# A change to a kernel

A Trainium2 kernel in Tile for eight cores. Each change is traced through the code before it is run; then its result is given, and at the end why.

## The reference

~~~python
import numpy as np
import jax
import jax.numpy as jnp
def _softmax(x, axis=-1):
    return jax.nn.softmax(x, axis=axis)
def _gelu(x):
    return jax.nn.gelu(x, approximate=True)
def _silu(x):
    return jax.nn.silu(x)
def _sigmoid(x):
    return jax.nn.sigmoid(x)
def _layernorm(x, axis=-1, eps=1e-05):
    m = jnp.mean(x, axis=axis, keepdims=True)
    v = jnp.var(x, axis=axis, keepdims=True)
    return (x - m) / jnp.sqrt(v + eps)
def _scatter_add(tgt, idx, src, axis=0):
    return tgt.at[idx].add(src)
def _segment_sum(src, seg, n):
    return jax.ops.segment_sum(src, seg, n)
kernel_name = 'mk_adj_preln_d2_adj_r2_287347'
def setup_float32(seed: int=0):
    np.random.seed(seed)
    _w = jnp.asarray
    def _rec_inputs():
        import jax
        import jax.numpy as jnp
        _gk = jax.random.key(0)
        x = -0.0005207 + 1.001 * jax.random.normal(jax.random.fold_in(_gk, 1), (4096, 128), jnp.float32)
        _w = (1.0 + jnp.arange(4096, dtype=jnp.float32)) ** (-0.5)
        _w = _w / _w.mean()
        _pij = jnp.clip(0.000488281 * _w[:, None] * _w[None, :], 0.0, 1.0)
        _a = jax.random.uniform(jax.random.fold_in(_gk, 2), (4096, 4096)) < _pij
        _af = _a.astype(jnp.float32)
        adj = _af
        return (x, adj)
    x, adj = _rec_inputs()
    def _L0_gnn_setup():
        import jax, jax.numpy as jnp
        import numpy as np
        NEG_INF = -9000000000000000.0
        NEG_SLOPE = 0.2
        key = jax.random.key(0)
        k1, k2, k3, k4 = jax.random.split(key, 4)
        N, d_in, d_out = (4096, 128, 128)
        x = jax.random.normal(k1, (N, d_in), dtype=jnp.float32)
        adj = jax.random.randint(k2, (N, N), 0, 2).astype(jnp.float32)
        W = jax.random.normal(k3, (d_in, d_out), dtype=jnp.float32) * (1.0 / np.sqrt(d_in))
        a = jax.random.normal(k4, (2 * d_out,), dtype=jnp.float32) * (1.0 / np.sqrt(2 * d_out))
        return {'x': x, 'adj': adj, 'W': W, 'a': a}
    _L0_gnn_all = _L0_gnn_setup()
    _L0_gnn_in = {k: v for k, v in _L0_gnn_all.items() if k in ('W', 'a')}
    del _L0_gnn_all
    def _L1_gnn_setup():
        import jax, jax.numpy as jnp
        import numpy as np
        N = 4096
        D = 128
        CUTOFF = 1.0
        MU = 1.0
        SIGMA = 0.5
        def sensitivity(r, mu, sigma):
            return jnp.exp(-(1.0 / r - 1.0 / mu) ** 2 / (2.0 * sigma * sigma))
        key = jax.random.key(0)
        k_z, k_d, k_w = jax.random.split(key, 3)
        z = jax.random.normal(k_z, (N, D), dtype=jnp.float32)
        dist_matrix = jax.random.uniform(k_d, (N, N), dtype=jnp.float32) * 2.0 + 0.05
        W = jax.random.normal(k_w, (D, D), dtype=jnp.float32)
        B = jnp.zeros((D,), dtype=jnp.float32)
        return {'z': z, 'dist_matrix': dist_matrix, 'W': W, 'B': B}
    _L1_gnn_all = _L1_gnn_setup()
    _L1_gnn_in = {k: v for k, v in _L1_gnn_all.items() if k in ('W', 'B')}
    del _L1_gnn_all
    return {'x': x, 'adj': adj, 'L0_gnn_W': _L0_gnn_in['W'], 'L0_gnn_a': _L0_gnn_in['a'], 'L1_gnn_W': _L1_gnn_in['W'], 'L1_gnn_B': _L1_gnn_in['B']}
def reference_float32(x, adj, L0_gnn_W, L0_gnn_a, L1_gnn_W, L1_gnn_B):
    import jax
    import jax.numpy as jnp
    def _L0_gnn_ref(x, adj, W, a):
        import jax, jax.numpy as jnp
        import numpy as np
        NEG_INF = -9000000000000000.0
        NEG_SLOPE = 0.2
        d_out = W.shape[1]
        Wh = x @ W
        e_src = Wh @ a[:d_out]
        e_dst = Wh @ a[d_out:]
        e = jax.nn.leaky_relu(e_src[:, None] + e_dst[None, :], NEG_SLOPE)
        N = Wh.shape[0]
        mask = (adj > 0) | jnp.eye(N, dtype=bool)
        e = jnp.where(mask, e, NEG_INF)
        alpha = jax.nn.softmax(e, axis=1)
        h = alpha @ Wh
        return h
    def _L1_gnn_ref(z, dist_matrix, W, B):
        import jax, jax.numpy as jnp
        import numpy as np
        N = 4096
        D = 128
        CUTOFF = 1.0
        MU = 1.0
        SIGMA = 0.5
        def sensitivity(r, mu, sigma):
            return jnp.exp(-(1.0 / r - 1.0 / mu) ** 2 / (2.0 * sigma * sigma))
        msg = z @ W + B
        sens = sensitivity(dist_matrix, MU, SIGMA)
        weights = jnp.where(dist_matrix < CUTOFF, sens, 0.0)
        return weights @ msg
    h = jnp.maximum(_layernorm(x, axis=-1), 0.0)
    x = x + _L0_gnn_ref(h, adj, L0_gnn_W, L0_gnn_a)
    h = jnp.maximum(_layernorm(x, axis=-1), 0.0)
    x = x + _L1_gnn_ref(h, adj, L1_gnn_W, L1_gnn_B)
    return x
_drawn_inputs = setup_float32
def setup_float32(seed=0):
    import zlib
    import numpy as np
    out = dict(_drawn_inputs(seed))
    spreads = {'L1_gnn_B': (0.0, 0.1)}
    factors = {}
    for name, (base, spread) in spreads.items():
        noise = np.random.default_rng([zlib.crc32(name.encode()), seed]).standard_normal(out[name].shape)
        drawn = base * np.exp(spread * noise) if base else spread * noise
        out[name] = jnp.asarray(drawn.astype(out[name].dtype))
    for name, factor in factors.items():
        out[name] = (out[name] * factor).astype(out[name].dtype)
    return out
def setup_inputs():
    return {k: jnp.asarray(v).astype(jnp.bfloat16) for k, v in setup_float32(0).items()}
def reference(**inputs):
    out = reference_float32(**{k: v.astype(jnp.float32) for k, v in inputs.items()})
    return jax.tree.map(lambda v: v.astype(jnp.bfloat16), out)
~~~

## The kernel

This version passes the check below.

~~~python
import math
from concourse import bass, mybir
from concourse.libnrt import PhysicalAddress, get_dma_mask_from_physical, logical_to_physical_core_id
BF = mybir.dt.bfloat16
F32 = mybir.dt.float32
F16 = mybir.dt.float16
I16 = mybir.dt.int16
I32 = mybir.dt.int32
ALU = mybir.AluOpType
ACT = mybir.ActivationFunctionType
ENG = mybir.EngineType
RG = [list(range(8))]
CORES = ("core_a", "core_b", "hbm")
EPS = 1e-5
NEG10 = -14080
PAY = 130
BOUND = 30.0
F_MAX = math.exp(40.0)
GUARD = (ENG.DVE, ENG.PE, ENG.Pool)
HEAT, WARM = 9, 4
NEWT_CLAMP, NEWT_C, NEWT_S = -14976, 8.53125, 0.05505395
DERF = math.sqrt(math.pi) / 2
LN_EXP_SET = 6
def input_shard_spec():
    return {"x": (CORES, None), "adj": (CORES, None)}
def after(tc, ins, dep):
    tc.add_manual_dep(
        ins.ins, dep.ins.name,
        mybir.DependencyInfo(mybir.DependencyClass.Sync, mybir.DependencyReason.DATA), reason="dma order",
    )
def kernel(tc, ins, outs):
    nc = tc.nc
    x, adj, W0, a0, W1, B1 = (ins[k] for k in ("x", "adj", "L0_gnn_W", "L0_gnn_a", "L1_gnn_W", "L1_gnn_B"))
    out = outs[0]
    pid = nc.sync.partition_id()
    with (
        tc.sbuf_pool(name="const", bufs=1) as cp,
        tc.sbuf_pool(name="big", bufs=1) as bp,
        tc.sbuf_pool(name="work", bufs=3) as gp,
        tc.sbuf_pool(name="guard", bufs=1) as fp,
        tc.psum_pool(name="tr", bufs=1) as trp,
        tc.psum_pool(name="acc", bufs=1) as accp,
        tc.manual_schedule(engines={ENG.DVE, ENG.Activation, ENG.PE, ENG.SP, ENG.Pool}),
    ):
        x_sb = cp.tile([128, 4, 128], BF, name="x_sb")
        nc.sync.dma_start(out=x_sb[:], in_=x[:, :].rearrange("(p b) d -> p b d", b=4))
        w0_sb = cp.tile([128, 128], BF, name="w0_sb")
        nc.scalar.dma_start(out=w0_sb[:], in_=W0[:, :])
        a_bc = cp.tile([128, 256], BF, name="a_bc")
        nc.sync.dma_start(out=a_bc[:], in_=a0[:].unsqueeze(0).to_broadcast([128, 256]))
        nc.scalar.add_instruction(
            mybir.InstLoadActFuncSet(
                name=nc.get_next_instruction_name(), act_func_set_id=LN_EXP_SET, engine=ENG.Activation, ins=[], outs=[]
            )
        )
        adj_sb = bp.tile([128, 8, 4, 512], BF, name="adj_sb")
        adj_v = adj[:, :].rearrange("(p b) (c j) -> c p b j", b=4, c=8)
        for c in range(3):
            nc.sync.dma_start(out=adj_sb[:, c], in_=adj_v[c])
        ident = cp.tile([128, 128], BF, name="ident")
        nc.gpsimd.memset(ident[:], 0.0)
        nc.gpsimd.affine_select(
            out=ident[:], in_=ident[:], compare_op=ALU.not_equal, fill=1.0, base=0,
            pattern=[[-1, 128]], channel_multiplier=1,
        )
        mhalf = cp.tile([128, 4], F32, name="mhalf")
        nc.vector.memset(mhalf[:], -0.5)
        ones = cp.tile([128, 128], BF, name="ones")
        nc.vector.memset(ones[:], 1.0)
        ones4 = cp.tile([128, 512], BF, name="ones4")
        nc.vector.memset(ones4[:], 1.0)
        junk_ps = accp.tile([128, 512], F32, name="acc1")
        for k in range(HEAT):
            nc.tensor.matmul(
                junk_ps[:], lhsT=ones[:], rhs=ones4[:], start=(k == 0), stop=(k == HEAT - 1)
            )
        yT = bp.tile([128, 32, 512], F16, name="yT")
        wT = yT[:].bitcast(BF)
        tn = ("trA", "trC", "trB")
        rt = {}
        def tiles(c, halves=(0, 1)):
            if c not in rt:
                rt[c] = trp.tile([128, 4, 4, 128], BF, name=tn[c % 3])
            for h in halves:
                for u in (2 * h, 2 * h + 1):
                    for ib in range(4):
                        blk = adj_sb[:, c, ib].rearrange("p (q e) -> p e q", e=4)[:, u]
                        nc.tensor.transpose(rt[c][:, u, ib], blk, ident[:])
        def ln(c, us=slice(0, 4)):
            nc.scalar.activation(
                out=yT[:, 4 * c + us.start:4 * c + us.stop].rearrange("p u i -> p (u i)"),
                in_=rt[c][:, us].rearrange("p u b i -> p (u b i)"), func=ACT.Ln, bias=1e-18,
            )
        def clip(c):
            ysl = yT[:, 4 * c:4 * c + 4]
            nc.vector.tensor_scalar(
                out=ysl.bitcast(I16), in0=ysl.bitcast(I16), scalar1=NEG10, scalar2=None, op0=ALU.min
            )
        def exp(c):
            ysl = yT[:, 4 * c:4 * c + 4]
            nc.scalar.activation(out=ysl, in_=ysl, func=ACT.Exp, scale=-1.0)
        def derf(c):
            nc.scalar.activation(
                out=wT[:, 4 * c:4 * c + 4], in_=yT[:, 4 * c:4 * c + 4],
                func=ACT.Derivative_Erf, scale=math.sqrt(2.0), bias=-math.sqrt(2.0),
            )
        ident16 = cp.tile([128, 128], F16, name="ident16")
        nc.gpsimd.tensor_copy(ident16[:], ident[:])
        nu, ne = {}, {}
        def newt_a(c):
            nu[c] = cp.tile([128, 4, 512], BF, name=f"nu{c}")
            ne[c] = cp.tile([128, 4, 512], F16, name=f"ne{c}")
            nc.vector.tensor_scalar(
                out=nu[c][:].bitcast(I16), in0=adj_sb[:, c].bitcast(I16), scalar1=-1.0, scalar2=float(NEWT_CLAMP),
                op0=ALU.mult, op1=ALU.min,
            )
            for h in range(2):
                hs = slice(2 * h, 2 * h + 2)
                nc.gpsimd.tensor_tensor(out=ne[c][:, hs], in0=adj_sb[:, c, hs], in1=nu[c][:, hs], op=ALU.mult)
        def newt_b(c):
            for h in range(2):
                e = ne[c][:, 2 * h:2 * h + 2]
                nc.gpsimd.tensor_scalar(out=e, in0=e, scalar1=1.0, scalar2=NEWT_C, op0=ALU.mult, op1=ALU.add)
                nc.gpsimd.tensor_tensor(out=e, in0=e, in1=nu[c][:, 2 * h:2 * h + 2], op=ALU.mult)
        def newt_s(c):
            for h in range(2):
                e = ne[c][:, 2 * h:2 * h + 2]
                nc.gpsimd.tensor_scalar(out=e, in0=e, scalar1=NEWT_S, scalar2=1.0, op0=ALU.mult, op1=ALU.add)
        def newt_c(c):
            v = ne[c][:].bitcast(I16)
            nc.vector.tensor_scalar(out=v, in0=v, scalar1=NEG10, scalar2=None, op0=ALU.min)
        def newt_t(c, tag):
            pt = trp.tile([128, 4, 4, 128], F16, name=tag)
            for u in range(4):
                for ib in range(4):
                    blk = ne[c][:, ib].rearrange("p (q e) -> p e q", e=4)[:, u]
                    nc.tensor.transpose(pt[:, u, ib], blk, ident16[:])
            return pt
        def newt_w(c, pt, parts=1):
            n = 4 // parts
            for k in range(0, 4, n):
                nc.scalar.activation(
                    out=wT[:, 4 * c:4 * c + 4, k * 128:(k + n) * 128],
                    in_=pt[:, :, k:k + n].rearrange("p u b i -> p u (b i)"),
                    func=ACT.Derivative_Erf, scale=math.sqrt(2.0),
                )
        st0 = cp.tile([128, 4, 6], F32, name="st0")
        mv0 = cp.tile([128, 4, 2], F32, name="mv0")
        rs0 = cp.tile([128, 4], F32, name="rs0")
        for b in range(4):
            nc.vector.bn_stats(st0[:, b], x_sb[:, b])
        for b in range(4):
            nc.vector.bn_aggr(mv0[:, b], st0[:, b])
        nc.scalar.activation(out=rs0[:], in_=mv0[:, :, 1], func=ACT.Ln, bias=EPS)
        nc.scalar.activation(out=rs0[:], in_=rs0[:], func=ACT.Exp, scale=-0.5)
        wa = cp.tile([128, 2], F32, name="wa")
        junk = cp.tile([128, 2, 128], F32, name="junk")
        for k in range(2):
            nc.vector.scalar_tensor_tensor(
                out=junk[:, k], in0=w0_sb[:], scalar=1.0, in1=a_bc[:, k * 128:(k + 1) * 128],
                op0=ALU.mult, op1=ALU.mult, accum_out=wa[:, k:k + 1],
            )
        wab = cp.tile([128, 2], BF, name="wab")
        nc.vector.tensor_copy(wab[:], wa[:])
        hn0 = cp.tile([128, 4, 128], BF, name="hn0")
        for b in range(4):
            nc.vector.tensor_scalar(
                out=hn0[:, b], in0=x_sb[:, b], scalar1=mv0[:, b, 0:1], scalar2=rs0[:, b:b + 1],
                op0=ALU.subtract, op1=ALU.mult,
            )
        wsrc = cp.tile([128, 128], BF, name="wsrc")
        nc.vector.tensor_scalar(out=wsrc[:], in0=ones[:], scalar1=wa[:, 0:1], scalar2=None, op0=ALU.mult)
        pt_sd = accp.tile([128, 512], F32, name="acc0")
        pt0 = pt_sd[:, 0:256].bitcast(BF).rearrange("p (b i) -> p b i", b=4)
        sd = pt_sd[:, 256:264].rearrange("p (b k) -> p b k", b=4)
        for b in range(4):
            nc.tensor.transpose(pt0[:, b], hn0[:, b], ident[:])
        hT = cp.tile([128, 4, 128], BF, name="hT")
        nc.vector.tensor_scalar(out=hT[:], in0=pt0, scalar1=0.0, scalar2=None, op0=ALU.max)
        for b in range(4):
            nc.tensor.matmul(sd[:, b], lhsT=hT[:, b], rhs=wab[:], start=(b == 0), stop=(b == 3))
        wh = accp.tile([128, 4, 128], F32, name="acc1")
        s_ps = trp.tile([128, 512], F32, name="trB")
        for b in range(4):
            nc.tensor.matmul(wh[:, b], lhsT=hT[:, b], rhs=w0_sb[:], start=(b == 0), stop=(b == 3))
        nc.tensor.matmul(s_ps[:], lhsT=wsrc[:], rhs=hT[:].rearrange("p b i -> p (b i)"), start=True, stop=True)
        tiles(0)
        F_exp = cp.tile([128, 4], F32, name="F_exp")
        F_own = cp.tile([128, 4], F32, name="F_own")
        d_own = cp.tile([128, 4], F32, name="d_own")
        D_bc = cp.tile([128, 512], BF, name="D_bc")
        mine = cp.tile([128, 4, PAY], BF, name="mine")
        nc.gpsimd.memset(mine[:, :, 129:130], 0.0)
        qd = cp.tile([128, 4, 2], F32, name="qd")
        nc.scalar.activation(out=qd[:, :, 0], in_=sd[:, :, 1], func=ACT.Exp, scale=0.8, bias=-0.8 * BOUND)
        nc.scalar.activation(out=qd[:, :, 1], in_=sd[:, :, 1], func=ACT.Copy)
        nc.scalar.activation(out=F_exp[:], in_=sd[:, :, 1], func=ACT.Exp, scale=0.2)
        for dst in (F_own[:], mine[:, :, 128]):
            nc.vector.tensor_scalar(
                out=dst, in0=F_exp[:], scalar1=1.0 / F_MAX, scalar2=F_MAX, op0=ALU.max, op1=ALU.min
            )
        sent = nc.vector.tensor_tensor(
            out=mine[:, :, 0:128], in0=wh[:], in1=F_own[:].unsqueeze(2).to_broadcast([128, 4, 128]), op=ALU.mult
        )
        every = cp.tile([128, 8, 4, PAY], BF, name="every")
        eqd = cp.tile([128, 8, 4, 2], F32, name="eqd")
        ev_f = every[:].rearrange("p r b f -> p r (b f)")
        eqd_f = eqd[:].rearrange("p r b f -> p r (b f)")
        with tc.collective(replica_groups=RG, shared_outs=[eqd_f, ev_f], sems=2) as cc:
            inc0 = cc.remote_dma_broadcast_einops(
                eqd_f, qd[:].rearrange("p b f -> p (b f)"), remote_sem=cc.sems[0], repeat="R p f -> S p R f"
            )
            inc1 = cc.remote_dma_broadcast_einops(
                ev_f, mine[:].rearrange("p b f -> p (b f)"), remote_sem=cc.sems[1], repeat="R p f -> S p R f"
            )
            cc.wait_inc(cc.sems[0], inc0, acquire=[eqd_f])
            cc.wait_inc(cc.sems[1], inc1, acquire=[ev_f])
        nc.scalar.activation(out=D_bc[:], in_=s_ps[:], func=ACT.Exp, scale=-0.8, bias=-0.8 * BOUND)
        nc.scalar.activation(out=d_own[:], in_=sd[:, :, 0], func=ACT.Exp, scale=-0.8, bias=-0.8 * BOUND)
        def hold(dma):
            after(tc, dma, sent)
        hold(nc.sync.dma_start(out=adj_sb[:, 3], in_=adj_v[3]))
        dgl = cp.tile([128, 4], BF, name="dgl")
        with nc.allow_non_contiguous_dma(reason="diagonal"):
            nc.sync.dma_start(
                out=dgl[:].unsqueeze(2),
                in_=bass.AP(tensor=adj.tensor if hasattr(adj, "tensor") else adj, offset=pid * 512,
                            ap=[[4 * 4096 + 4, 128], [4097, 4], [1, 1]]),
            )
        for c in range(4, 8):
            nc.sync.dma_start(out=adj_sb[:, c], in_=adj_v[c])
        w1_sb = cp.tile([128, 128], BF, name="w1_sb")
        nc.sync.dma_start(out=w1_sb[:], in_=W1[:, :])
        b_bc = cp.tile([128, 128], BF, name="b_bc")
        nc.sync.dma_start(out=b_bc[:], in_=B1[:].unsqueeze(0).to_broadcast([128, 128]))
        h2 = cp.tile([128, 4, PAY], BF, name="h2")
        nc.gpsimd.memset(h2[:, :, 128:130], 1.0)
        gq = cp.tile([128, 4], F32, name="gq")
        cd = cp.tile([128, 4], F32, name="cd")
        cdiag = cp.tile([128, 4, 128], BF, name="cdiag")
        acc = []
        gts = {}
        s_own = cp.tile([128, 4], F32, name="s_own")
        nc.scalar.activation(out=s_own[:], in_=sd[:, :, 0], func=ACT.Copy)
        ones36 = cp.tile([128, 36], F32, name="ones36")
        nc.gpsimd.memset(ones36[:], 1.0)
        cnt = cp.tile([128, 1], F32, name="cnt")
        over = cp.tile([128, 36], F32, name="over")
        flag = cp.tile([1, 1], I32, name="flag")
        def guard():
            for src, o in ((eqd[:, :, :, 1].rearrange("p r b -> p (r b)"), slice(0, 32)), (s_own[:], slice(32, 36))):
                nc.vector.tensor_tensor(out=over[:, o], in0=src, in1=src, op=ALU.mult)
            nc.vector.scalar_tensor_tensor(
                out=over[:], in0=over[:], scalar=BOUND * BOUND, in1=ones36[:], op0=ALU.is_gt, op1=ALU.mult, accum_out=cnt[:]
            )
            total = pt_sd[0:1, 300:301]
            nc.tensor.matmul(total, lhsT=cnt[:], rhs=ones36[:, 0:1], start=True, stop=True)
            clip(0)
            nc.vector.tensor_copy(flag[:], total)
            acc.extend(accp.tile([128, 2, 129], F32, name=f"acc{g}") for g in range(2))
        def vec(t, between=None):
            gts[t] = gp.tile([128, 4, 512], BF, name="gt")
            for u in range(4):
                nc.vector.tensor_scalar(
                    out=gts[t][:, u], in0=D_bc[:], scalar1=eqd[:, t, u, 0:1], scalar2=None, op0=ALU.max
                )
            if between is not None:
                between()
            for h in range(2):
                hs = slice(2 * h, 2 * h + 2)
                g2 = gts[t][:, hs].rearrange("p u i -> p (u i)")
                nc.vector.tensor_tensor(
                    out=g2, in0=g2, in1=rt[t][:, hs].rearrange("p u b i -> p (u b i)").bitcast(I16), op=ALU.min
                )
        def amm(t, blocks=range(4), us=range(4)):
            for u in us:
                for b in blocks:
                    nc.tensor.matmul(
                        acc[b // 2][:, b % 2], lhsT=gts[t][:, u, b * 128:(b + 1) * 128], rhs=every[:, t, u, 0:129],
                        start=(t == 0 and u == 0 and b % 2 == 0), stop=(t == 7 and u == 3 and b % 2 == 1),
                    )
        ln(0)
        newt_a(1)
        tiles(2)
        tiles(1)
        ln(2)
        nc.vector.tensor_tensor(out=gq[:], in0=qd[:, :, 0], in1=d_own[:], op=ALU.max)
        vec(0, guard)
        exp(0)
        amm(0)
        rv = nc.values_load(
            flag[0:1, 0:1], engines=GUARD, min_val=0, max_val=128 * 36,
            skip_runtime_bounds_check_because="a count of at most 36 in each of 128 partitions",
        )
        newt_b(1)
        newt_s(1)
        vec(1, lambda: clip(2))
        exp(2)
        tiles(3)
        ln(3)
        amm(1)
        tiles(4)
        ln(4)
        vec(2)
        amm(2)
        nc.vector.scalar_tensor_tensor(out=cd[:], in0=dgl[:], scalar=0.0, in1=gq[:], op0=ALU.is_le, op1=ALU.mult)
        vec(3, lambda: clip(3))
        exp(3)
        for b in range(4):
            nc.gpsimd.tensor_scalar(out=cdiag[:, b], in0=ident[:], scalar1=cd[:, b:b + 1], scalar2=None, op0=ALU.mult)
        tiles(5)
        newt_a(5)
        newt_b(5)
        amm(3)
        tiles(6)
        ln(6)
        vec(4, lambda: clip(4))
        exp(4)
        amm(4)
        tiles(7)
        ln(7)
        vec(5, lambda: clip(6))
        exp(6)
        amm(5)
        vec(6, lambda: clip(7))
        exp(7)
        for b in range(4):
            nc.tensor.matmul(acc[b // 2][:, b % 2], lhsT=cdiag[:, b], rhs=mine[:, b, 0:129], start=False, stop=False)
        amm(6)
        vec(7)
        amm(7, us=(0, 1))
        for g in range(2):
            amm(7, (2 * g, 2 * g + 1), (2, 3))
        newt_c(1)
        with tc.If(rv > 0, preferred_fallthrough_block=False):
            base = fp.tile([128, 1], F32, name="base")
            nc.gpsimd.memset(base[:], math.e)
            rest = fp.tile([128, 32], F32, name="rest")
            nc.vector.tensor_copy(rest[:], eqd[:, :, :, 1].rearrange("p r b -> p (r b)"))
            part = fp.tile([128, 3, 32], BF, name="part")
            for k in range(3):
                nc.vector.tensor_copy(part[:, k], rest[:])
                nc.vector.tensor_tensor(out=rest[:], in0=rest[:], in1=part[:, k], op=ALU.subtract)
            d_all = fp.tile([128, 8, 512], F32, name="d_all")
            for c in range(8):
                pd = trp.tile([128, 4, 128], F32, name="trC")
                for u in range(4):
                    for k in range(3):
                        nc.tensor.matmul(
                            pd[:, u], lhsT=part[:, k, 4 * c + u:4 * c + u + 1].to_broadcast([128, 128]), rhs=ident[:],
                            start=(u == 0 and k == 0), stop=(u == 3 and k == 2),
                        )
                nc.vector.tensor_copy(d_all[:, c].rearrange("p (q e) -> p e q", e=4), pd[:])
            finv = fp.tile([128, 32], F32, name="finv")
            nc.vector.reciprocal(finv[:], every[:, :, :, 128].rearrange("p r b -> p (r b)"))
            es = fp.tile([128, 4], F32, name="es")
            nc.vector.tensor_tensor(out=es[:], in0=s_own[:], in1=qd[:, :, 1], op=ALU.add)
            nc.vector.scalar_tensor_tensor(out=es[:], in0=es[:], scalar=0.2, in1=es[:], op0=ALU.mult, op1=ALU.max)
            top = fp.tile([128, 4], F32, name="top")
            for b in range(4):
                sb = s_own[:, b:b + 1]
                tb = top[:, b:b + 1]
                pen = fp.tile([128, 8, 512], BF, name="pen")
                nc.vector.tensor_scalar(
                    out=pen[:], in0=adj_sb[:, :, b], scalar1=0.0, scalar2=-1e38, op0=ALU.is_le, op1=ALU.mult
                )
                e = fp.tile([128, 8, 512], F32, name="e")
                nc.vector.tensor_scalar(out=e[:], in0=d_all[:], scalar1=sb, scalar2=None, op0=ALU.add)
                nc.vector.scalar_tensor_tensor(out=e[:], in0=e[:], scalar=0.2, in1=e[:], op0=ALU.mult, op1=ALU.max)
                nc.vector.tensor_tensor(out=e[:], in0=e[:], in1=pen[:], op=ALU.min)
                nc.vector.tensor_reduce(out=tb, in_=e[:].rearrange("p c j -> p (c j)"), axis=mybir.AxisListType.X, op=ALU.max)
                nc.vector.tensor_tensor(out=tb, in0=tb, in1=es[:, b:b + 1], op=ALU.max)
                nc.vector.tensor_scalar(out=e[:], in0=e[:], scalar1=tb, scalar2=None, op0=ALU.subtract)
                p = fp.tile([128, 8, 512], BF, name="p")
                nc.gpsimd.tensor_tensor(
                    out=p[:].rearrange("p c j -> p (c j)"), in0=base[:].to_broadcast([128, 4096]),
                    in1=e[:].rearrange("p c j -> p (c j)"), op=ALU.pow,
                )
                for h in range(2):
                    pt = trp.tile([128, 16, 128], BF, name="trC")
                    lt = fp.tile([128, 16, 128], BF, name="lt")
                    for k in range(16):
                        t, u = divmod(16 * h + k, 4)
                        nc.tensor.transpose(pt[:, k], p[:, t].rearrange("p (q e) -> p e q", e=4)[:, u], ident[:])
                    for k in range(16):
                        n = 16 * h + k
                        nc.vector.tensor_scalar(
                            out=lt[:, k], in0=pt[:, k], scalar1=finv[:, n:n + 1], scalar2=None, op0=ALU.mult
                        )
                    for k in range(16):
                        t, u = divmod(16 * h + k, 4)
                        nc.tensor.matmul(
                            acc[b // 2][:, b % 2], lhsT=lt[:, k], rhs=every[:, t, u, 0:129],
                            start=(b % 2 == 0 and h == 0 and k == 0), stop=False,
                        )
            nc.vector.tensor_tensor(out=es[:], in0=es[:], in1=top[:], op=ALU.subtract)
            nc.gpsimd.tensor_tensor(out=es[:], in0=base[:].to_broadcast([128, 4]), in1=es[:], op=ALU.pow)
            nc.vector.scalar_tensor_tensor(out=es[:], in0=dgl[:], scalar=0.0, in1=es[:], op0=ALU.is_le, op1=ALU.mult)
            fown = fp.tile([128, 4], F32, name="fown")
            nc.vector.reciprocal(fown[:], mine[:, :, 128])
            nc.vector.tensor_tensor(out=es[:], in0=es[:], in1=fown[:], op=ALU.mult)
            for b in range(4):
                ld = fp.tile([128, 128], BF, name="ld")
                nc.vector.tensor_scalar(out=ld[:], in0=ident[:], scalar1=es[:, b:b + 1], scalar2=None, op0=ALU.mult)
                nc.tensor.matmul(
                    acc[b // 2][:, b % 2], lhsT=ld[:], rhs=mine[:, b, 0:129], start=False, stop=(b % 2 == 1)
                )
        npt = {1: newt_t(1, "trA")}
        for c in (0, 2, 3, 4, 6, 7):
            derf(c)
        newt_w(1, npt[1])
        warm = trp.tile([128, 512], F32, name="trB")
        for k in range(WARM):
            nc.tensor.matmul(
                warm[:], lhsT=ident[:], rhs=D_bc[:], start=(k == 0), stop=(k == WARM - 1)
            )
        x1 = cp.tile([128, 4, 128], F32, name="x1")
        rinv = cp.tile([128, 4], F32, name="rinv")
        r1 = cp.tile([128, 4, 128], F32, name="r1")
        st1 = cp.tile([128, 4, 6], F32, name="st1")
        mv1 = cp.tile([128, 4, 2], F32, name="mv1")
        ve1 = cp.tile([128, 4], F32, name="ve1")
        rs1 = cp.tile([128, 4], F32, name="rs1")
        h2s = [cp.tile([128, 8, 2, PAY], BF, name=f"h2s{g}") for g in range(2)]
        h2f = [t[:].rearrange("p r b f -> p r (b f)") for t in h2s]
        GS = [slice(0, 2), slice(2, 4)]
        with tc.collective(replica_groups=RG, shared_outs=h2f, sems=2) as cc:
            incs = []
            def resid(g):
                nc.vector.reciprocal(rinv[:, GS[g]], acc[g][:, :, 128])
                for b in (2 * g, 2 * g + 1):
                    nc.vector.scalar_tensor_tensor(
                        out=x1[:, b], in0=acc[g][:, b % 2, 0:128], scalar=rinv[:, b:b + 1], in1=x_sb[:, b],
                        op0=ALU.mult, op1=ALU.add,
                    )
            def norm(g):
                for b in (2 * g, 2 * g + 1):
                    nc.vector.bn_stats(st1[:, b], x1[:, b])
                for b in (2 * g, 2 * g + 1):
                    nc.vector.bn_aggr(mv1[:, b], st1[:, b])
                nc.vector.tensor_scalar(out=ve1[:, GS[g]], in0=mv1[:, GS[g], 1], scalar1=EPS, scalar2=None, op0=ALU.add)
                nc.gpsimd.tensor_tensor(out=rs1[:, GS[g]], in0=ve1[:, GS[g]], in1=mhalf[:, GS[g]], op=ALU.pow)
                for b in (2 * g, 2 * g + 1):
                    nc.vector.tensor_scalar(
                        out=r1[:, b], in0=x1[:, b], scalar1=mv1[:, b, 0:1], scalar2=0.0, op0=ALU.subtract, op1=ALU.max
                    )
            def send(g):
                for b in (2 * g, 2 * g + 1):
                    nc.vector.tensor_scalar(
                        out=h2[:, b, 0:128], in0=r1[:, b], scalar1=rs1[:, b:b + 1], scalar2=None, op0=ALU.mult
                    )
                incs.append(cc.remote_dma_broadcast_einops(
                    h2f[g], h2[:, GS[g]].rearrange("p b f -> p (b f)"), remote_sem=cc.sems[g], repeat="R p f -> S p R f"
                ))
            resid(0)
            norm(0)
            resid(1)
            send(0)
            norm(1)
            send(1)
            for g in range(2):
                cc.wait_inc(cc.sems[g], incs[g], acquire=[h2f[g]])
        newt_s(5)
        newt_c(5)
        bsc = cp.tile([128, 128], F32, name="bsc")
        nc.vector.tensor_scalar(out=bsc[:], in0=b_bc[:], scalar1=DERF, scalar2=None, op0=ALU.mult)
        acc2 = [accp.tile([128, 2, 129], F32, name=f"acc{g}") for g in range(2)]
        def l1mm(gi, gj, chunks):
            for c in chunks:
                for q in range(2):
                    for b in (2 * gi, 2 * gi + 1):
                        nc.tensor.matmul(
                            acc2[gi][:, b % 2], lhsT=wT[:, 4 * c + 2 * gj + q, b * 128:(b + 1) * 128],
                            rhs=h2s[gj][:, c, q, 0:129],
                            start=c == 0 and gj == 0 and q == 0 and b % 2 == 0,
                            stop=c == 5 and gj == 1 and q == 1 and b % 2 == 1,
                        )
        for gj in range(2):
            for gi in range(2):
                l1mm(gi, gj, (0, 2, 3, 4))
        npt[5] = newt_t(5, "trC")
        newt_w(5, npt[5], 2)
        for gi, chunks in ((0, (6, 7, 1)), (1, (6, 7)), (0, (5,))):
            for c in chunks:
                for gj in range(2):
                    l1mm(gi, gj, (c,))
        zn = cp.tile([128, 4, 128], BF, name="zn")
        zT = cp.tile([128, 4, 128], BF, name="zT")
        xr = cp.tile([128, 4, 128], F32, name="xr")
        x2 = cp.tile([128, 4, 128], BF, name="x2")
        res = [adj_sb[:, g, :, :].rearrange("p b j -> p (b j)").rearrange("p (r f) -> p r f", r=8) for g in range(2)]
        out_v = out[:, :].rearrange("(r p g b) d -> g p r (b d)", r=8, g=2, b=2)
        rsum = cp.tile([128, 4], F32, name="rsum")
        ptz = trp.tile([128, 2, 8, 128], BF, name="trC")
        def tail(g, between=None):
            nc.scalar.activation(out=zn[:, GS[g]], in_=acc2[g][:, :, 0:128], func=ACT.Copy, scale=DERF)
            nc.scalar.activation(out=rsum[:, GS[g]], in_=acc2[g][:, :, 128], func=ACT.Copy)
            if between:
                between[0]()
            for q in range(2):
                nc.tensor.transpose(ptz[:, g, q], zn[:, 2 * g + q], ident[:])
            nc.scalar.activation(out=zT[:, GS[g]], in_=ptz[:, g, 0:2], func=ACT.Copy)
            for b in (2 * g, 2 * g + 1):
                nc.vector.scalar_tensor_tensor(
                    out=xr[:, b], in0=bsc[:], scalar=rsum[:, b:b + 1], in1=x1[:, b], op0=ALU.mult, op1=ALU.add,
                )
            if between:
                between[1]()
            o = trp.tile([128, 2, 128], F32, name=("trB", "trA")[g])
            for q in range(2):
                nc.tensor.matmul(o[:, q], lhsT=zT[:, 2 * g + q], rhs=w1_sb[:], start=(q == 0), stop=(q == 1))
            nc.vector.tensor_tensor(out=x2[:, GS[g]], in0=o[:], in1=xr[:, GS[g]], op=ALU.add)
        tail(0, [lambda gj=gj: l1mm(1, gj, (1,)) for gj in range(2)])
        for gj in range(2):
            l1mm(1, gj, (5,))
        tail(1)
        with tc.collective(replica_groups=RG, shared_outs=res, sems=2) as cc:
            for arm in tc.SwitchCoreId([ENG.Pool]):
                rank = arm.logical % 8
                root = logical_to_physical_core_id(arm.logical - rank, arm.node_id_4)
                to = PhysicalAddress.from_phys(root)
                if rank:
                    for g in range(2):
                        cc.remote_dma(
                            res[g][:, rank], x2[:, GS[g]].rearrange("p b f -> p (b f)"), remote_sem=cc.sems[g],
                            pid=to.pnc, routing_id=to.rid,
                            dma_engine_mask=get_dma_mask_from_physical(int(arm) % 128, root),
                        )
                else:
                    cc.wait_entry_barrier(synchronizes=[])
                    inc = 0
                    for r in range(1, 8):
                        frm = logical_to_physical_core_id(arm.logical + r, arm.node_id_4)
                        inc += bin(get_dma_mask_from_physical(frm, root)).count("1")
                    for g in range(2):
                        cc.wait_inc(cc.sems[g], inc, acquire=[res[g][:, 1:8]])
        for g in range(2):
            nc.scalar.dma_start(out=out_v[g, :, 0], in_=x2[:, GS[g]].rearrange("p b f -> p (b f)"))
            nc.sync.dma_start(out=out_v[g, :, 1:8], in_=res[g][:, 1:8])
~~~

## The check

Each version is built for the chip and then run in the instruction-level simulator with its race detector on. The run must end, and the outputs must be finite and agree with the reference within bounds. A version can fail by a data race, a semaphore race, a deadlock, NaN or inf, wrong values, a read of memory that it has not written, or a refusal by the build. The simulator fills memory that was never written with NaN and refuses most reads of bytes that still belong to an earlier tile. Tile gives a tile its slot at its first write; tiles of one tag take their slots in the order in which the code first writes them, while other ready work may be reordered; a deadlock over slots is found when the kernel is built.

## Change 1, to the kernel above

~~~diff
--- before.py
+++ after.py
@@ -251,7 +251,7 @@
             for src, o in ((eqd[:, :, :, 1].rearrange("p r b -> p (r b)"), slice(0, 32)), (s_own[:], slice(32, 36))):
                 nc.vector.tensor_tensor(out=over[:, o], in0=src, in1=src, op=ALU.mult)
             nc.vector.scalar_tensor_tensor(
-                out=over[:], in0=over[:], scalar=BOUND * BOUND, in1=ones36[:], op0=ALU.is_gt, op1=ALU.mult, accum_out=cnt[:]
+                out=over[:], in0=over[:], scalar=0.0, in1=ones36[:], op0=ALU.is_gt, op1=ALU.mult, accum_out=cnt[:]
             )
             total = pt_sd[0:1, 300:301]
             nc.tensor.matmul(total, lhsT=cnt[:], rhs=ones36[:, 0:1], start=True, stop=True)
@@ -367,7 +367,7 @@
                 e = fp.tile([128, 8, 512], F32, name="e")
                 nc.vector.tensor_scalar(out=e[:], in0=d_all[:], scalar1=sb, scalar2=None, op0=ALU.add)
                 nc.vector.scalar_tensor_tensor(out=e[:], in0=e[:], scalar=0.2, in1=e[:], op0=ALU.mult, op1=ALU.max)
-                nc.vector.tensor_tensor(out=e[:], in0=e[:], in1=pen[:], op=ALU.min)
+                nc.vector.tensor_tensor(out=e[:], in0=e[:], in1=pen[:], op=ALU.add)
                 nc.vector.tensor_reduce(out=tb, in_=e[:].rearrange("p c j -> p (c j)"), axis=mybir.AxisListType.X, op=ALU.max)
                 nc.vector.tensor_tensor(out=tb, in0=tb, in1=es[:, b:b + 1], op=ALU.max)
                 nc.vector.tensor_scalar(out=e[:], in0=e[:], scalar1=tb, scalar2=None, op0=ALU.subtract)
~~~

### Trace

1. The hunks.
   - Hunk 1, in `guard()`: the scalar `BOUND * BOUND` (900) becomes `0.0`. It touches `over`, `cnt`, then `total` (a word of the `acc0` bank), `flag` and `rv`.
   - Hunk 2, inside `tc.If(rv > 0, ...)`: `ALU.min` of `e` and `pen` becomes `ALU.add`. It touches `e` (F32 [128,8,512]) and reads `pen` (BF). No tile, tag, semaphore or shape changes.

2. Hunk 1's value. `over` holds squares of 36 scores per partition, 32 from `eqd` and 4 from `s_own`. A square above 0 counts 1, so `cnt` is about 36 per partition. The matmul against `ones36[:, 0:1]` gives about 128 * 36 = 4608. Does that leave the declared range? `max_val=128 * 36` is 4608, so even the full count fits, and it is exact in fp32 and I32. So `rv > 0` holds on every core and the guarded block now runs.

3. Which engines enter? `GUARD` is DVE, PE, Pool, and `rv` is loaded on those. The block issues only `nc.vector`, `nc.tensor` and `nc.gpsimd`. No collective lies inside, so no core can miss a peer there. Closed.

4. PSUM in the block. `pd` is 4*128*4 = 2048 bytes, and `pt` is 16*128*2 = 4096 bytes, the size of `rt` tiles of `trC`. The last earlier `trC` tile is `rt[7]`, since `tn[7 % 3]` is `trC`; its readers `ln(7)` and `vec(7)` come before. Slots are decided at build, and this code was already built. DVE copies and PE writes of one `trC` bank are ordered by Tile's tracking.

5. `d_all`. For c=0, u=0, k=0 `start` clears the bank; k=1,2 accumulate. At u=1, k=0 the bits of those columns are clear, so it overwrites, as the Trainium skill's PSUM page states for a matmul without the first flag. The last, u=3, k=2, stops. Each output row is the column of `part` against `ident`, so `pd[:, u, n]` is the score of node 4n+u. The copy through `(q e) -> e q` puts it at column 4n+u, matching `adj_v`. Three bf16 parts restore the fp32 score closely.

6. Hunk 2. `pen` is -1e38 where `adj` <= 0, otherwise a zero. Does `add` preserve the mask? An edge gives e + 0 = e; a non-edge gives about -1e38. The former `min` would have clamped positive edge scores to 0, which is wrong once this block runs; `add` is the reference's mask. Could it overflow? bf16 and fp32 reach about 3.4e38, and subtracting a small `tb` changes nothing. The operands are both SBUF on VectorE, one F32 and one BF, as before.

7. Softmax. `top` includes `es`, the leaky self score, so exponents are at most 0 up to rounding. `pow` of e to -1e38 underflows to 0, not NaN. All of `base`, `e` and `p` are in SBUF, legal for Pool. `rest`, `part`, `finv`, `es` and every `top` column are written before their reads.

8. Weights. `finv[:, n]`, n = 4t+u, inverts `every[:, t, u, 128]`; the same bf16 F cancels in column 128. The feature columns were multiplied by fp32 `F_own`, so a bf16 rounding remains, as in the main path. The transposed `p[:, t]` slice u has node 4q+u on partition q, as `every` does.

9. Does the old sum in `acc` leak in? At b=0, h=0, k=0 `start` clears the whole bank. Columns 0..128 then accumulate over 32 blocks. b=1 has no start, but columns 129..257 still have clear bits, so its first matmul overwrites. b=2 and b=3 do likewise in `acc[1]`. The `ld` matmuls follow and stop at b=1 and b=3. Correct replacement.

10. Diagonal. `es - top` is powered, kept where `dgl` <= 0, and divided by `mine[:, :, 128]`; then `ld` times `mine` adds the self term exactly once. The denominator in column 128 is near 1 or more, so `reciprocal` in `resid` is finite.

11. After the block. `newt_t(1, "trA")` and the `derf` calls use `ne[1]`, `rt` slots and `yT`; the block writes none of these. It reads `adj_sb`, whose reuse as `res` comes in the last collective, after this core's output has depended on `acc`. A peer's write into it falls under that collective's shared outs. The builder's entry handling is not printed and is unaltered.

12. Weighing. The forced branch recomputes the same attention, and the second hunk makes its mask right. The riskiest new access is the restart of `acc` over the old sums, closed by `start=(b % 2 == 0 and h == 0 and k == 0)`. What remains is unseen behaviour of a branch now taken. The forecast is a pass.

Verdict before the run: it passes the check (chance of passing: 87 in 100).

### Result

The version passed the check.

## Why change 1 passed

A near version gave wrong values:

~~~text
AssertionError: relative error 1.472719e-01 > 2e-2
assert 0.14727185138044832 < 0.02
~~~

From that version to this one:

~~~diff
--- before.py
+++ after.py
@@ -368,5 +368,5 @@
                 nc.vector.tensor_scalar(out=e[:], in0=d_all[:], scalar1=sb, scalar2=None, op0=ALU.add)
                 nc.vector.scalar_tensor_tensor(out=e[:], in0=e[:], scalar=0.2, in1=e[:], op0=ALU.mult, op1=ALU.max)
-                nc.vector.tensor_tensor(out=e[:], in0=e[:], in1=pen[:], op=ALU.min)
+                nc.vector.tensor_tensor(out=e[:], in0=e[:], in1=pen[:], op=ALU.add)
                 nc.vector.tensor_reduce(out=tb, in_=e[:].rearrange("p c j -> p (c j)"), axis=mybir.AxisListType.X, op=ALU.max)
                 nc.vector.tensor_tensor(out=tb, in0=tb, in1=es[:, b:b + 1], op=ALU.max)
~~~

Hunk 1 lowers the threshold to `scalar=0.0`, so nearly every squared score counts, `rv > 0` holds, and the block under `tc.If(rv > 0, ...)` replaces the main path's sums in `acc`. In the original kernel a core whose count is zero skips that block, so its mask line does not reach that core's sums in `acc`.

The place that could most easily break is the mask. `pen` is 0 on an edge and -1e38 elsewhere. With `op=ALU.add` an edge keeps its score and a non-edge goes to about -1e38, whose power is 0. With `ALU.min` a non-edge is masked too, but an edge with a positive score is cut to 0, so its softmax weight is too small against the negative scores and the diagonal.

The near version differs only in that line, and its message is `relative error 1.472719e-01 > 2e-2`: finite and wrong, as a clamped attention would be. The rule comes from the code: where an edge can have a positive score, an additive 0 or -1e38 penalty must be added, not taken as a minimum.

The rest of the replacement holds because `start=(b % 2 == 0 and h == 0 and k == 0)` clears the bank's bits, so the old sums are overwritten, and the `ld` matmuls put the diagonal back.

On a chip. No chip run of this version is shown, and a pass in the simulator leaves that open.

The trace in hindsight. The forecast was right. Step 6 decided it: it saw that `min` "would have clamped positive edge scores to 0" and that `add` restores the reference's mask. Steps 2 and 9 carry the rest: the branch is taken, and `acc` is restarted rather than added to.

Step 10's "near 1 or more" holds: `top` is either an edge's score, whose `p` is 1, or the self score, which enters through `p` where `dgl` > 0 and through `ld` where `dgl` <= 0. The other terms are not negative, so only bf16 rounding can bring the sum slightly below 1.

Step 11 rested on entry handling that is not printed; the pass settles that doubt for the simulator. Its "rt slots" is loose: the block does write the `trC` slot, as step 4 says, but `newt_t(1, "trA")` takes `trA`.

To carry over. When a change makes a rarely taken branch run, work its mask out on an edge with a positive score as well as on a non-edge, and check that the branch's first matmul into a shared accumulator clears the old sums.
